# A change to a kernel

A Trainium2 kernel in raw Bass. Each change is traced through the code before it is run; then its result is given, and at the end why.

## The inputs

From the reference program:

~~~python
kernel_name = 'mk_decoder_preln_d4_seqx_r8_226d7c'
~~~

The reference program's inputs, by name, type and shape:

~~~text
x: float32 [8, 128, 256]
ctx_2048: float32 [8, 128, 256]
fside_S2_0: float32 [128]
L0_attn_w_qkv: float32 [384, 256]
L0_attn_w_proj: float32 [256, 256]
L0_attn_q_gain: float32 [16]
L0_ffn_Wr: float32 [32, 256]
L0_ffn_U: float32 [32, 256, 16]
L0_ffn_V: float32 [32, 16, 256]
L0_ffn_attr: float32 [32, 32]
L0_ffn_Wa: float32 [1, 32]
L1_attn_Wq: float32 [256, 256]
L1_attn_Wk: float32 [256, 256]
L1_attn_Wv: float32 [256, 256]
L1_attn_Wo: float32 [256, 256]
L1_attn_bank_weights: float32 [16, 4]
L1_attn_memories: float32 [4, 16, 16, 16]
L1_attn_memory_norms: float32 [4, 16, 16]
L1_xattn_Wq: float32 [256, 256]
L1_xattn_bq: float32 [256]
L1_xattn_Wkv: float32 [256, 512]
L1_xattn_bkv: float32 [512]
L1_xattn_Wp: float32 [256, 256]
L1_xattn_bp: float32 [256]
L1_ffn_gate_W_packed: int32 [2048, 128]
L1_ffn_gate_scales: float32 [2048, 8]
L1_ffn_up_W_packed: int32 [2048, 128]
L1_ffn_up_scales: float32 [2048, 8]
L1_ffn_down_W_packed: int32 [256, 1024]
L1_ffn_down_scales: float32 [256, 64]
L2_attn_w_qkv: float32 [768, 256]
L2_attn_w_out: float32 [256, 256]
L2_attn_b_out: float32 [256]
L2_xattn_k: float32 [16, 256]
L2_ffn_gate_w: float32 [704, 256]
L2_ffn_up_w: float32 [704, 256]
L2_ffn_down_w: float32 [256, 704]
L2_ffn_gate_s: float32 [704]
L2_ffn_up_s: float32 [704]
L2_ffn_down_s: float32 [256]
L3_attn_Wqkv: float32 [768, 256]
L3_attn_WO: float32 [256, 256]
L3_xattn_wq: float32 [256, 256]
L3_xattn_bq: float32 [256]
L3_xattn_wkv: float32 [512, 256]
L3_xattn_bkv: float32 [512]
L3_xattn_wp: float32 [256, 256]
L3_xattn_bp: float32 [256]
L3_ffn_w_ln1: float32 [256]
L3_ffn_wq: float32 [256, 256]
L3_ffn_bq: float32 [256]
L3_ffn_wk: float32 [256, 256]
L3_ffn_bk: float32 [256]
L3_ffn_wv: float32 [256, 256]
L3_ffn_bv: float32 [256]
L3_ffn_wo: float32 [256, 256]
L3_ffn_w_ln2: float32 [256]
L3_ffn_w_router: float32 [256, 8]
L3_ffn_w_gate_e: float32 [8, 256, 176]
L3_ffn_w_up_e: float32 [8, 256, 176]
L3_ffn_w_down_e: float32 [8, 176, 256]
L3_ffn_w_sh_gate: float32 [256, 704]
L3_ffn_w_sh_up: float32 [256, 704]
L3_ffn_w_sh_down: float32 [704, 256]
L3_ffn_w_sh_eg: float32 [256, 1]
~~~

## The kernel

This version passes the check below. Parts that the changes do not touch are left out, as marked.

~~~python
import math
from contextlib import ExitStack
import numpy as np
import concourse.bass as bass
from concourse import mybir
F32 = mybir.dt.float32
BF16 = mybir.dt.bfloat16
I32 = mybir.dt.int32
I16 = mybir.dt.int16
ALU = mybir.AluOpType
ACT = mybir.ActivationFunctionType
AX = mybir.AxisListType
P = 128
NB = 8
E = 256
H = 16
HD = 16
G = 4
TG = G * P
EC = E // P
PARTS = 6
PR = PARTS * HD
# ... lines 23 to 25 left out
BITS = 3
# ... lines 27 to 46 left out
CONSTB = [("identb", P), ("mqk", P), ("mkq", P), ("selh", H * P), ("onesb", P), ("sele", 12 * P)]
def width(pack):
    return sum(w for _, w in pack)
def kernel(**inputs):
# ... lines 51 to 88 left out
        bank=row(a["L1_attn_bank_weights"].reshape(EC, 8, 4).transpose(0, 2, 1)))
# ... lines 90 to 103 left out
    def columns(w):
        return np.concatenate([w, np.zeros(768 - 704, f)]).reshape(6, P).T
    packs["l2f"] = dict(gs=columns(a["L2_ffn_gate_s"]), us=columns(a["L2_ffn_up_s"]), ds=row(a["L2_ffn_down_s"]))
# ... lines 107 to 119 left out
    head = np.arange(H * BITS) // BITS
    cb = dict(identb=np.eye(P), mqk=np.where(p[None] > p[:, None], MASKED, 0),
              mkq=np.where(p[:, None] > p[None], MASKED, 0),
              selh=tall(np.repeat((head[:, None] == np.arange(H)[None]), P, 1).astype(f)), onesb=np.ones((P, P)),
              sele=tall((np.arange(9 * BITS)[:, None] % 9 == expert[None]).astype(f)))
# ... lines 125 to 151 left out
    out = nc.dram_tensor("out", (NB, P, E), F32, kind="ExternalOutput").ap()
# ... lines 153 to 156 left out
def decoder(nc, ap, out):
    with ExitStack() as ctx:
        def sb(name, shape, dt=F32):
            return ctx.enter_context(nc.sbuf_tensor(name, shape, dt))
        const = sb("const", [P, width(PACKS["const"])])
        constb = sb("constb", [P, width(CONSTB)], BF16)
        keep = sb("keep", [P, width(PACKS["keep"])])
        half_at = [0, max(width(PACKS[n]) for n in HALF if HALF[n] == 0)]
        arena = sb("arena", [P, half_at[1] + max(width(PACKS[n]) for n in HALF if HALF[n] == 1)])
        w3 = sb("w3", [P, 2, EC, E])
        aw_row = sb("aw_row", [P, 32])
        bank_w = sb("bank_w", [P, EC, 4, 8])
        v_scale = sb("v_scale", [P, 4])
        log255 = sb("log255", [P, 1])
        half_neg = sb("half_neg", [P, G * 32])
        KTX = sb("KTX", [P, H, NB * P], BF16)
        VX = sb("VX", [P, NB, H, 32], BF16)
        acts = sb("acts", [P, 6, G, E])
        X, XN, HN, CTX = (acts[:, i] for i in range(4))
        XT, CXT = (acts[:, 4 + i].rearrange("p g e -> p (g e)").rearrange("p (c t) -> p c t", c=EC) for i in range(2))
        O = sb("O", [P, G, E])
        scratch = sb("scratch", [P, 3, 2048])
        F, F2, PT = (scratch[:, i] for i in range(3))
        Fh = F.rearrange("p (g h d) -> p g h d", g=G, d=HD)
        F2h = F2.rearrange("p (g h d) -> p g h d", g=G, d=HD)
        V = sb("V", [P, G, H, 32])
        QS = sb("QS", [P, 2, H, PARTS, HD], BF16)
        KS = sb("KS", [P, 2, H, PARTS, HD], BF16)
        QTX = sb("QTX", [P, H, TG], BF16)
        QT, KT = (QTX[:].rearrange("p h t -> p (h t)")[:, i * 2 * H * P:(i + 1) * 2 * H * P]
                  .rearrange("p (a h t) -> p a h t", a=2, h=H) for i in range(2))
        OT = sb("OT", [P, 512])
# ... lines 189 to 198 stand in the diff
        sums = sb("sums", [P, G, H])
        small = sb("small", [P, 16, G * 32])
        mask2 = sb("mask2", [P, G, 32])
        combs = sb("combs", [P, G, BITS, 9], BF16)
        stat = sb("stat", [P, G, 6])
        mv = sb("mv", [P, G, 2])
        rstd = sb("rstd", [P, G])
        PS = ctx.enter_context(nc.psum_tensor("PS", [P, 8, 512], F32))
        f1 = nc.dram_tensor("f1_weights", (F1_CHUNKS, P, CH), F32, kind="Internal").ap()
        def psb(b, n=1):
            return PS[:, b:b + n].rearrange("p b f -> p (b f)").bitcast(BF16)
# ... lines 210 to 218 left out
        def partb(name):
            at = 0
            for n, w in CONSTB:
                if n == name:
                    break
                at += w
            return constb[:, at:at + w]
# ... lines 226 to 230 left out
        ident, identb = part("const", "ident"), partb("identb")
# ... lines 232 to 234 left out
        def S(name):
            if name not in sems:
                sems[name] = ctx.enter_context(nc.semaphore(name))
            return sems[name]
        def step(eng, ins, name):
            counts[name] = counts.get(name, 0) + 1
            ins.then_inc(S(name), 1)
            eng.wait_ge(S(name), counts[name])
        def signal(ins, name):
            counts[name] = counts.get(name, 0) + 1
            ins.then_inc(S(name), 1)
# ... lines 246 to 249 left out
        def split_steps(e, D, src, hi, mid, lo, r):
            n = len(hi.shape) - len(src.shape)
            def over(x, slots):
                return spread(x, 2, slots.shape[2]) if n else x
            first = (lambda s: s[:, :, 0]) if n else (lambda s: s)
            D(e.tensor_copy(hi, over(src, hi)))
            D(e.tensor_tensor(r, src, first(hi), ALU.subtract))
            D(e.tensor_copy(mid, over(r, mid)))
            D(e.tensor_tensor(r, r, first(mid), ALU.subtract))
            return e.tensor_copy(lo, r)
        def split_q(e, D, src, i):
# ... lines 261 to 263 left out
            return split_steps(e, D, src, t[:, :, 0:3], t[:, :, 3:5], t[:, :, 5], r)
        def split_k(e, D, src, i, rest=1):
# ... lines 266 to 268 left out
            D(split_steps(e, D, src, t[:, :, 0], t[:, :, 1], t[:, :, 2], r))
            D(e.tensor_copy(t[:, :, 3:5], t[:, :, 0:2]))
            return e.tensor_copy(t[:, :, 5], t[:, :, 0])
        def quantise(e, D, x, s, rs, amax, levels=127.0):
            D(e.tensor_reduce(amax, x, AX.X, ALU.max, apply_absolute_value=True))
            D(e.tensor_scalar(s, amax, 1.0 / levels, 1e-8, ALU.mult, ALU.max))
            D(e.reciprocal(rs, s))
            over = len(x.shape) - 1
            D(e.tensor_tensor(x, x, spread(rs, over, x.shape[-1]), ALU.mult))
# ... lines 278 to 281 left out
        qtx_flat = QTX[:].rearrange("p h t -> p (h t)").bitcast(F32)
# ... lines 283 to 289 left out
        dve_mem = dict(codes=[words(tail, 0), words(tail, 1)], scales=[words(tail, 2), words(acts_flat, 0)],
                       outs=[words(F, 0, 2), words(F2, 0, 2)], mag=words(qtx_flat, 2), sign=words(qtx_flat, 3),
                       val=words(qtx_flat, 4), over=words(PT, 0))
# ... lines 293 to 298 left out
        def decode(e, D, N, mem, i):
            c16 = mem["over"].bitcast(I16)[:, 0:W]
            mag, sign = mem["mag"].bitcast(I16), mem["sign"].bitcast(I16)
            val, over, factor = (mem[n].bitcast(BF16) for n in ("val", "over", "sign"))
            if e is nc.gpsimd:
# ... lines 304 to 312 left out
                N(e.tensor_scalar(factor, factor, 0.125, 0.5, ALU.mult, ALU.add))
            else:
                D(e.tensor_copy(c16, mem["codes"][i % 2].bitcast(I32)))
                for nib in range(2):
                    N(e.tensor_scalar(words(mag, nib), c16, 4 * nib, 7, ALU.logical_shift_right, ALU.bitwise_and))
                    (D if nib else N)(e.tensor_scalar(words(sign, nib), c16, 4 * nib + 3, 1, ALU.logical_shift_right,
                                                      ALU.bitwise_and))
                N(e.tensor_scalar(factor, sign, -1.0, 0.5, ALU.mult, ALU.add))
            N(e.tensor_scalar(over, mag, 4.0, 0.0, ALU.subtract, ALU.max))
# ... lines 322 to 326 left out
            for nib in range(2):
                v = words(val, nib)
                for m in range(2):
                    o = mem["outs"][i % 2].rearrange("p (r w) -> p r w", r=2)[:, :, m * E + nib * P:m * E + nib * P + P]
                    N(e.tensor_tensor(o, v[:, m * E:(m + 1) * E].rearrange("p (r n) -> p r n", r=2),
                                      sc[:, m * E:(m + 1) * E].rearrange("p (r n) -> p r n", r=2), ALU.mult))
                o = mem["outs"][i % 2][:, nib * W + 2 * E:nib * W + 3 * E]
                ins = e.tensor_tensor(o, v[:, 2 * E:3 * E], sc[:, 2 * E:3 * E], ALU.mult)
                if nib == 0:
                    N(ins)
            return ins
        def pool_pieces(pool, n):
            def Q(ins, name="g_pool"):
# ... lines 340 to 359 left out
        with nc.Block() as block:
# ... lines 361 to 378 left out
            def _(pe):
# ... lines 380 to 420 left out
                for b in range(NB):
# ... lines 422 to 426 left out
                    for h in range(H):
                        mm = pe.transpose(psb(4 * (b % 2), 2)[0:PR, h * P:(h + 1) * P],
                                          KS[:, b % 2, h].rearrange("p s d -> p (s d)"), identb)
                    mm.then_inc(S("p_kt"), 1)
                pe.wait_ge(S("p_vi"), 1)
                for b in range(NB):
                    if b >= 2:
                        pe.wait_ge(S("p_vx"), b - 1)
                    for c in range(4):
                        mm = pe.transpose(psb(2 + b % 2)[:, c * P:(c + 1) * P], VTI[:, c, b * P:(b + 1) * P], identb)
                    mm.then_inc(S("p_vt"), 1)
            @block.scalar
            def _(act):
                def A(ins, name="p_act"):
                    step(act, ins, name)
# ... lines 442 to 444 left out
                for i in range(4):
                    A(act.copy(CAT[:, i // 2, (i % 2) * 512:(i % 2 + 1) * 512], PS[:, 4 + i, :]), "p_ctxT")
                for t in range(8):
                    act.wait_ge(S("p_v"), t + 1)
                    A(act.activation(VT[:, t // 2, (t % 2) * 512:(t % 2 + 1) * 512], PS[:, t % 4, :], ACT.Identity,
                                     bias=pro["bv"][:, t // 2:t // 2 + 1]), "p_vT")
                act.wait_ge(S("p_small"), 1)
                A(act.activation(small[:, 0, 0:32], PS[:, 6, 0:32], ACT.Exp, scale=-1.0), "p_exp")
                act.wait_ge(S("p_bank"), 1)
                A(act.activation(small[:, 1, 0:64], small[:, 1, 0:64], ACT.Exp), "p_exp")
                for b in range(NB):
                    act.wait_ge(S("p_kt"), b + 1)
                    A(act.copy(KTX[0:PR, :, b * P:(b + 1) * P],
                               psb(4 * (b % 2), 2)[0:PR, :].rearrange("p (h t) -> p h t", h=H)), "p_kT")
                for b in range(NB):
                    act.wait_ge(S("p_vt"), b + 1)
                    A(act.copy(VX[:, b].rearrange("p h d -> p (h d)"), psb(2 + b % 2)[:, 0:512]), "p_vx")
# ... lines 462 to 473 left out
            def _(dve):
                def D(ins, name="p_dve"):
                    step(dve, ins, name)
                D(dve.memset(log255[:], math.log(255.0)))
# ... lines 478 to 498 left out
                am, s, rs = small[:, 2, 0:4], small[:, 3, 0:4], small[:, 4, 0:4]
                D(quantise(dve, D, w3n, s, rs, am))
                D(dve.tensor_tensor(w3n, w3n, spread(s, 2, E), ALU.mult), "p_w3q")
                dve.wait_ge(S("p_k"), 1)
                D(dve.tensor_tensor(KA.rearrange("p b h d -> p b (h d)"),
                                    PS[:, 4:8].rearrange("p b (a e) -> p (b a) e", a=2),
                                    spread(pro["bk"], 1, NB), ALU.add), "p_kev")
                am, s, rs = small[:, 5], small[:, 6], small[:, 7]
                KAf = KA.rearrange("p b h d -> p (b h) d")
                D(quantise(dve, D, KAf, s, rs, am))
# ... lines 509 to 515 left out
                D(dve.tensor_reduce(small[:, 8, 0:H].rearrange("p (c h) -> p c h", c=EC), bk, AX.X, ALU.max))
# ... lines 517 to 520 left out
                D(dve.tensor_reduce(small[:, 8, 0:H].rearrange("p (c h) -> p c h", c=EC), bs, AX.X, ALU.add))
# ... lines 522 to 529 left out
                for b in range(NB):
# ... lines 531 to 534 left out
                D(dve.tensor_reduce(small[:, 2, 0:4], VT, AX.X, ALU.max, apply_absolute_value=True))
                D(dve.tensor_scalar(small[:, 3, 0:4], small[:, 2, 0:4], 1.0 / 127.0, 1e-8, ALU.mult, ALU.max))
                D(dve.reciprocal(small[:, 4, 0:4], small[:, 3, 0:4]))
                D(dve.tensor_copy(v_scale[:], small[:, 3, 0:4]))
# ... lines 539 to 543 left out
                def N(ins, name="p_dve"):
                    signal(ins, name)
                for i in range(DVE_PIECES):
                    dve.wait_ge(S(f"f_ld{i % 2}"), 32 * (i // 2 + 1))
                    if i >= 2:
                        dve.wait_ge(S(f"f_st{i % 2}"), 32 * (i // 2))
                    D(decode(dve, D, N, dve_mem, i), "f_out")
# ... lines 551 to 557 stand in the diff
                 "l3a", "l3o", "l3x", "l3p", "h1", "h1o", "h2"]
        T = {n: i for i, n in enumerate(TURNS)}
        BY_NORM = {"l2o": 2, "l3o": 3, "h1o": 5}
        TIN = {n: i for i, n in enumerate(t for t in TURNS if t != "ctx" and t not in BY_NORM)}
        LINEAR = ["l0q", "l0p", "l0h", "l0v", "l1q", "l1m", "l1p", "xq", "xp", "l2q", "l2p", "l3q", "l3p", "yq", "ykv", "yp",
                  "hq", "hp", "hr"]
        L = {n: G * i for i, n in enumerate(LINEAR)}
# ... lines 565 to 573 left out
        def w3d(pk, n, c=EC):
            return packw[pk, n].rearrange("p (c n) -> p c n", c=c)
        toep = QTX[:].rearrange("p h t -> p (h t)").bitcast(F32).rearrange("p (h l) -> p h l", h=H)
        QSf = QS[:].rearrange("p a h s d -> p a h (s d)")
        KSf = KS[:].rearrange("p a h s d -> p a h (s d)")
        selh = partb("selh").rearrange("p (h t) -> p h t", h=H)
# ... lines 580 to 587 stand in the diff
        def by_sequence(tile):
            return tile.rearrange("p c (g t) -> p (c g) t", g=G)
        def conv_of(h):
# ... lines 591 to 601 stand in the diff
                @block.sync
                def _(sp):
                    xv, cv = (ap[n].rearrange("b t e -> t b e") for n in ("x", "ctx"))
                    sp.dma_start(X, xv[:, bass.ds(it * G, G), :]).then_inc(S("ld_x"), 16)
                    sp.dma_start(CTX, cv[:, bass.ds(it * G, G), :]).then_inc(S("ld_c"), 16)
                    def pack(n):
# ... lines 608 to 643 left out
                    sp.dma_start(ov[:, bass.ds(it * G, G), :], X).then_inc(S("st_x"), 16)
                    sp.wait_ge(S("st_x"), 16)
                @block.tensor
                def _(pe):
# ... lines 648 to 685 left out
                    def attention(k):
                        nk, group = KV[k], H // KV[k]
                        def turn_queries(g):
                            n = k * G + g
                            pe.wait_ge(S("a_qs"), n + 1)
                            for s in range(2):
                                if n:
                                    pe.wait_ge(S(f"a_kT{s}"), n)
                                for h in range(8):
                                    mm = pe.transpose(psb(s)[0:PR, h * P:(h + 1) * P], QSf[:, g % 2, 8 * s + h], identb)
                                mm.then_inc(S("a_qt"), 1)
                        def turn_keys(g, s):
# ... lines 698 to 703 left out
                            for h in range(nk // 2):
                                mm = pe.transpose(psb(s)[0:PR, h * P:(h + 1) * P], KSf[:, g % 2, nk // 2 * s + h],
                                                  identb)
                            mm.then_inc(S("a_kt"), 1)
                        def scores_of(c, name, product):
                            if CAUSAL[k]:
                                pe.matmul(PS[:, 4 + c], identb, spread(partb(name), 1, 4), start=True, stop=False,
                                          skip_group_check=True)
                            for j in range(4):
                                a, b = product(4 * c + j)
                                mm = pe.matmul(PS[:, 4 + c, j * P:(j + 1) * P], a, b, start=j == 0 and not CAUSAL[k],
                                               stop=True, skip_group_check=True)
                            return mm
                        def scores(g, chunks):
# ... lines 718 to 721 left out
                            for c in chunks:
                                if n:
                                    pe.wait_ge(S("a_exp"), 4 * (n - 1) + c + 1)
                                scores_of(c, "mqk", lambda h: (QT[0:PR, g % 2, h], KT[0:PR, g % 2, h // group]))\
                                    .then_inc(S("a_s"), 1)
                        def maxima(g):
# ... lines 728 to 731 left out
                            pe.transpose(psb(3)[0:H * BITS, 0:P], NMS[:].rearrange("p h b -> p (h b)"), identb)\
                              .then_inc(S("a_mt"), 1)
                        def scores_turned(g):
                            for c in range(4):
                                pe.wait_ge(S("a_read"), 4 * (k * G + g) + c + 1)
                                scores_of(c, "mkq", lambda h: (KT[0:PR, g % 2, h // group], QT[0:PR, g % 2, h]))
                        def less_maxima(g):
                            pe.wait_ge(S("a_mT"), k * G + g + 1)
                            for c in range(4):
                                for j in range(4):
                                    mm = pe.matmul(PS[:, 4 + c, j * P:(j + 1) * P], selh[:, 4 * c + j], NMT[:],
                                                   start=False, stop=True, skip_group_check=True)
                                mm.then_inc(S("a_st"), 1)
                        def values(g, c):
                            pe.wait_ge(S("a_exp"), 4 * (k * G + g) + c + 1)
                            for j in range(4):
                                h = (4 * c + j) // group
                                mm = pe.matmul(PS[32 * j:32 * j + 32, 3, c * P:(c + 1) * P], V[:, g, h],
                                               PT[:, (4 * c + j) * P:(4 * c + j + 1) * P], start=True, stop=True)
# ... lines 751 to 829 left out
                    mm.then_inc(S("slot"), 1)
# ... lines 831 to 864 left out
                    for g in range(G):
                        pe.wait_ge(S("x_qs"), g + 1)
                        if g >= 2:
                            pe.wait_ge(S("x_qT"), g - 1)
                        for h in range(H):
                            mm = pe.transpose(psb(2 * (g % 2), 2)[0:PR, h * P:(h + 1) * P], QSf[:, g % 2, h], identb)
                        mm.then_inc(S("x_qt"), 1)
# ... lines 872 to 927 stand in the diff
                        if g == 0:
                            pe.wait_ge(S("x_ov"), 4)
                        for c in range(4):
                            mm = pe.transpose(PS[:, 2 + g % 2, c * P:(c + 1) * P], XO[:, c, g * P:(g + 1) * P], ident)
                        mm.then_inc(S("x_ott"), 1)
                    turn("l1o", chunk_of(O))
# ... lines 934 to 1001 left out
                    for g in range(G):
                        mm = pe.transpose(psb(2)[0:9 * BITS, g * P:(g + 1) * P],
                                          combs[:, g].rearrange("p b e -> p (b e)"), identb)
                    mm.then_inc(S("comb_t"), 1)
                    pe.wait_ge(S("comb_T"), 1)
                    for c in range(12):
                        if c >= 4:
                            pe.wait_ge(S(f"cb{c % 2}"), c // 2 - 1)
                        pe.matmul(PS[:, c % 4], partb("sele")[:, c * P:(c + 1) * P], COMB, start=True, stop=True)\
# ... lines 1011 to 1015 left out
                def _(act):
                    def A(ins, name="act"):
                        ins.then_inc(S(name), 1)
                    def turn(name):
                        dst = CXT if name == "ctx" else XT
                        for s in range(2):
                            act.wait_ge(S("t_ps"), 2 * T[name] + s + 1)
                            A(act.copy(dst[:, :, s * 2 * P:(s + 1) * 2 * P],
                                       PS[:, s].rearrange("p (c t) -> p c t", c=EC)), "t_out")
                    def bring_values(k, name, at):
                        nk = KV[k]
                        for g in range(G):
                            act.wait_ge(S("lin"), L[name] + g + 1)
                            A(act.copy(V[:, g, 0:nk, 0:HD], at(g).rearrange("p (h d) -> p h d", d=HD)), "a_v")
                    def attention(k):
                        def bring_queries(g):
                            n = k * G + g
                            for s in range(2):
                                act.wait_ge(S("a_qt"), 2 * n + s + 1)
                                A(act.copy(QT[0:PR, g % 2, 8 * s:8 * s + 8].rearrange("p h t -> p (h t)"),
                                           psb(s)[0:PR, :]), "a_qT")
                        def bring_keys(g):
# ... lines 1038 to 1041 left out
                            A(act.copy(KT[0:PR, g % 2, 0:m].rearrange("p h t -> p (h t)"), psb(0)[0:PR, 0:m * P]), "a_kT0")
                        bring_queries(0)
                        bring_keys(0)
                        for g in range(G):
# ... lines 1046 to 1051 left out
                            for c in range(4):
                                act.wait_ge(S("a_st"), 4 * n + c + 1)
                                A(act.activation(PT[:, c * 512:(c + 1) * 512], PS[:, 4 + c], ACT.Exp), "a_exp")
# ... lines 1055 to 1057 left out
                            A(act.copy(OT[:], PS[:, 3]), "a_ot")
# ... lines 1059 to 1066 left out
                    A(act.activation(small[:, 0], small[:, 0], ACT.Exp), "slot_e")
                    act.wait_ge(S("z_t"), 1)
                    for c in range(4):
                        A(act.copy(ZT[:, c], PS[:, c]), "z_T")
                    turn("l1a")
                    for g in range(G):
                        act.wait_ge(S("sig_m"), g + 1)
                        A(act.activation(HN[:, g], HN[:, g], ACT.Exp), "sig_e")
                    turn("l1s")
                    turn("l1c")
                    turn("l1x")
                    for g in range(G):
                        act.wait_ge(S("x_qt"), g + 1)
                        A(act.copy(QTX[0:PR, :, g * P:(g + 1) * P],
                                   psb(2 * (g % 2), 2)[0:PR, :].rearrange("p (h t) -> p h t", h=H)), "x_qT")
                    def exp_rows(i):
# ... lines 1083 to 1103 stand in the diff
                            at = first + i
                            m = last_rows if i == n - 1 else P
                            act.wait_ge(S("f_gu"), at + 1)
                            gate = PS[0:m, F_UP[i % 2][0]]
                            if at:
                                act.wait_ge(S("f_in"), at)
                            if kind == 1:
                                A(act.activation(tmp[:, 0], gate, ACT.Square), "f_a")
                                act.wait_ge(S("f_c"), at + 1)
                                A(act.activation(tmp[:, 2], tmp[:, 1], ACT.Tanh, scale=0.7978845608028654), "f_b")
                            elif kind == 2:
                                A(act.activation(tmp[0:m, 0], gate, ACT.Tanh, scale=small[0:m, 15, i:i + 1]), "f_a")
                            else:
                                A(act.activation(tmp[0:m, 0], gate, ACT.Tanh, scale=0.5), "f_a")
# ... lines 1118 to 1139 left out
                    A(act.activation(small[:, 0], small[:, 0], ACT.Exp), "rt_e")
                    act.wait_ge(S("comb_t"), 1)
                    act.wait_ge(S("comb_0"), 1)
                    A(act.copy(COMB[0:9 * BITS], psb(2)[0:9 * BITS, 0:TG]), "comb_T")
                    for c in range(0, 12, 2):
                        act.wait_ge(S("cb_ps"), c + 1)
                        A(act.copy(CB[:, c], PS[:, c % 4]), "cb0")
                    ffn(F1_CHUNKS + F2_CHUNKS, F3_CHUNKS, 3, 64)
                @block.gpsimd
                def _(pool):
                    def Q(ins, name="pool"):
                        step(pool, ins, name)
# ... lines 1152 to 1199 left out
                def _(dve):
                    def D(ins, name="dve"):
                        step(dve, ins, name)
                    def N(ins, name="dve"):
                        signal(ins, name)
                    roots = [0]
                    def root_ready(ins):
                        D(ins, "var")
# ... lines 1208 to 1210 left out
                    def add_to_x(g, x, y):
                        N(dve.tensor_tensor(X[:, g], x, y, ALU.add), "x_sum")
                        for i in ([g - 1] if g else []) + ([g] if g == G - 1 else []):
                            dve.wait_ge(S("x_sum"), counts["x_sum"] - (g - i))
                            N(dve.bn_stats(stat[:, i], X[:, i]))
                        have_stats[0] = True
                    def moments(src):
# ... lines 1218 to 1220 left out
                        else:
                            for g in range(G):
                                (D if g == G - 1 else N)(dve.bn_stats(stat[:, g], src[:, g]))
                        for g in range(G):
                            (D if g == G - 1 else N)(dve.bn_aggr(mv[:, g], stat[:, g]))
                    def layer_norm(turn=True):
                        moments(X)
                        root_ready(dve.tensor_scalar(rstd[:], mv[:, :, 1], EPS, None, ALU.add))
                        for g in range(G):
                            (D if g == G - 1 else N)(dve.tensor_scalar(
                                XN[:, g], X[:, g], mv[:, g, 0:1], rstd[:, g:g + 1], ALU.subtract, ALU.mult),
                                "t_in" if turn else "dve")
                    def rms_norm(src, dst, eps, w=None):
# ... lines 1234 to 1237 left out
                        for g in range(G):
                            if w is None:
                                (D if g == G - 1 else N)(dve.tensor_scalar(dst[:, g], src[:, g], rstd[:, g:g + 1], None,
                                                                           ALU.mult), "t_in")
                            else:
                                (D if g == G - 1 else N)(dve.scalar_tensor_tensor(dst[:, g], src[:, g], rstd[:, g:g + 1],
# ... lines 1244 to 1267 left out
                    def attention(k, queries, keys, rotate=None, bring=None):
# ... lines 1269 to 1316 left out
                        for g in range(G):
                            maxima(g)
                            dve.wait_ge(S("a_mt"), k * G + g + 1)
                            D(dve.tensor_copy(NMT[0:H * BITS], psb(3)[0:H * BITS, 0:P]), "a_mT")
# ... lines 1321 to 1334 left out
                    for g in range(G):
# ... lines 1336 to 1338 left out
                        (D if g == G - 1 else N)(dve.tensor_reduce(r20[:, g], F2h[:, g, 0:20], AX.X, ALU.add))
# ... lines 1340 to 1361 left out
                    D(dve.tensor_tensor(X, X, O[:], ALU.add))
                    stage_done()
                    def top2(x, n, where):
                        m8 = [small[:, 3, 8 * g:8 * g + 8] for g in range(G)]
                        def each(f):
                            for g in range(G):
                                (D if g == G - 1 else N)(f(g))
# ... lines 1369 to 1376 left out
                    dve.wait_ge(S("slot"), 1)
# ... lines 1378 to 1383 left out
                    D(dve.tensor_reduce(small[:, 5, 0:G], sc, AX.X, ALU.add))
# ... lines 1385 to 1387 left out
                    D(dve.tensor_reduce(small[:, 5, 0:G], sc, AX.X, ALU.add))
# ... lines 1389 to 1392 left out
                    D(dve.tensor_reduce(small[:, 5, 0:G], s2, AX.X, ALU.add))
# ... lines 1394 to 1415 left out
                    for g in range(G):
                        dve.wait_ge(S("lin"), L["l1m"] + g + 1)
                        for c in range(EC):
# ... lines 1419 to 1422 left out
                            ins = dve.tensor_reduce(HN[:, g, c * P:(c + 1) * P],
                                                    tmp[:, c].rearrange("p (n f) -> p f n", n=4), AX.X, ALU.add)
                            D(ins, "t_in" if c else "dve")
# ... lines 1426 to 1430 left out
                    for g in range(G):
                        dve.wait_ge(S("lin"), L["xq"] + g + 1)
                        (D if g == G - 1 else N)(dve.tensor_tensor(q[:, g], PS[:, 4 + g, 0:E], packw["l1x", "bq"],
                                                                   ALU.add))
                    D(dve.tensor_scalar(F[:, 0:G * E], F[:, 0:G * E], 0.25, None, ALU.mult))
                    qh, scale = heads_of(F[:, 0:G * E]), small[:, 3, 0:G * H]
                    D(quantise(dve, D, qh, scale, small[:, 4, 0:G * H], small[:, 2, 0:G * H]))
                    for g in range(G):
                        D(dve.tensor_tensor(qh[:, g * H:(g + 1) * H], qh[:, g * H:(g + 1) * H],
                                            spread(scale[:, g * H:(g + 1) * H], 2, HD), ALU.mult))
# ... lines 1441 to 1494 stand in the diff
                                            spread(rs[:, g], 2, HD), ALU.mult), "t_in")
                    add_output("xp", bias=packw["l1x", "bp"])
                    stage_done()
                    def ffn(first, n, kind, last_rows=P):
                        for i in range(n):
                            at = first + i
# ... lines 1501 to 1528 left out
                    for g in range(G):
                        ffn_output(0, g, F1_CHUNKS)
                        add_to_x(g, X[:, g], PS[:, 4 + g, 0:E])
                    stage_done()
                    def heads_in(name, scale, bias=None):
                        def bring(g):
                            dve.wait_ge(S("lin"), L[name] + g + 1)
                            qk = F[:, g * 512:(g + 1) * 512]
                            if bias is None:
                                N(dve.tensor_scalar(qk[:, 0:E], PS[:, wide_at(g), 0:E], scale, None, ALU.mult))
                                D(dve.tensor_copy(qk[:, E:], PS[:, wide_at(g), E:]))
                            else:
                                N(dve.tensor_tensor(V[:, g, :, 0:HD], heads_of(PS[:, wide_at(g) + 1, 0:E]),
                                                    heads_of(bias[:, 512:]), ALU.add))
                                D(dve.tensor_tensor(qk, PS[:, wide_at(g)], bias[:, 0:512], ALU.add))
# ... lines 1544 to 1548 left out
                    add_output("l2p", bias=packw["l2a", "bo"])
# ... lines 1550 to 1552 left out
                    for h in range(H):
# ... lines 1554 to 1558 left out
                        N(dve.tensor_reduce(by_sequence(CO)[:, :, 8 * h:8 * h + 8], y.rearrange("p b i j -> p b j i"),
                                            AX.X, ALU.add))
# ... lines 1561 to 1564 left out
                    D(dve.tensor_tensor(X, X, HN, ALU.add))
                    for g in range(G):
                        dve.wait_ge(S("conv_t"), g + 1)
                        add_to_x(g, X[:, g], PS[:, 4 + g, 0:E])
# ... lines 1569 to 1574 left out
                    for g in range(G):
                        ffn_output(1, g, F1_CHUNKS + F2_CHUNKS)
                        N(dve.tensor_tensor(HN[:, g], PS[:, 4 + g, 0:E], packw["l2f", "ds"], ALU.mult))
                    dve.wait_ge(S("dve"), counts["dve"])
                    for g in range(G):
                        add_to_x(g, X[:, g], HN[:, g])
# ... lines 1581 to 1587 left out
                    def quantised(src):
                        am, sc, rs = (small[:, i, 0:G] for i in (2, 3, 4))
                        D(dve.tensor_reduce(am, src, AX.X, ALU.max, apply_absolute_value=True))
                        D(dve.tensor_scalar(sc, am, 1.0 / 127.0, 1e-8, ALU.mult, ALU.max))
                        D(dve.reciprocal(rs, sc))
                        for g0 in (0, 2):
                            for a, b, u, v in ((rs, MAGIC, ALU.mult, ALU.add), (MAGIC, 127.0, ALU.subtract, ALU.min),
                                               (-127.0, sc, ALU.max, ALU.mult)):
                                for g in (g0, g0 + 1):
                                    x, y = (i if isinstance(i, float) else i[:, g:g + 1] for i in (a, b))
                                    (D if g > g0 else N)(dve.tensor_scalar(src[:, g], src[:, g], x, y, u, v),
# ... lines 1599 to 1607 left out
                    def keys_and_values(g):
                        dve.wait_ge(S("lin"), L["ykv"] + g + 1)
                        b = packw["l3x", "bkv"]
                        N(dve.tensor_tensor(V[:, g, :, 0:HD], heads_of(PS[:, 4 + g, E:]), heads_of(b[:, E:]), ALU.add))
# ... lines 1612 to 1614 left out
                    add_output("yp", bias=packw["l3x", "bp"])
# ... lines 1616 to 1624 left out
                    D(dve.tensor_tensor(X, X, XN, ALU.add))
# ... lines 1626 to 1628 left out
                    D(dve.tensor_reduce(small[:, 4, 0:G], lg[:, :, 0:8], AX.X, ALU.max))
# ... lines 1630 to 1632 left out
                    D(dve.tensor_reduce(small[:, 5, 0:G], lg[:, :, 0:8], AX.X, ALU.add))
# ... lines 1634 to 1655 left out
~~~

## The check

Each version is built for the chip and then run in the instruction-level simulator with its race detector on. The run must end, and the outputs must be finite and agree with the reference within bounds. A version can fail by a data race, a semaphore race, a deadlock, NaN or inf, wrong values, a read of memory that it has not written, or a refusal by the build. The simulator fills memory that was never written with NaN and refuses most reads of bytes that still belong to an earlier tile.

## Change 1, to the kernel above

~~~diff
--- before.py
+++ after.py
@@ -189,10 +189,7 @@
         NM = sb("NM", [P, 2, H])
         NMS = sb("NMS", [P, H, BITS], BF16)
         NMT = sb("NMT", [P, P], BF16)
-        XNM = sb("XNM", [P, 2, G])
-        XMR = sb("XMR", [P, G])
-        XMS = sb("XMS", [P, 2, G, BITS], BF16)
-        XMT = sb("XMT", [P, 2, TG], BF16)
+        XNM = sb("XNM", [P, 4, 2])
         res = sb("res", [P, 2, 256])
         ring = sb("ring", [P, RING, CH])
         tmp = sb("tmp", [P, 4, 512])
@@ -551,7 +548,6 @@
                 dve.wait_ge(S("p_vt"), 8)
                 D(dve.memset(V[:], 0.0))
                 N(dve.memset(NMT[:], 0.0))
-                N(dve.memset(XMT[:], 0.0))
                 D(dve.memset(V[:, :, :, HD:HD + 1], 1.0))
         clear()
         TURNS = ["ctx", "l0a", "l0o", "l0f", "l1a", "l1s", "l1c", "l1x", "l1o", "l1f", "l2a", "l2o", "l2x", "l2f",
@@ -580,8 +576,9 @@
         ZT = F2.rearrange("p (c t) -> p c t", c=4)
         CB = scratch[:, 0:3].rearrange("p i f -> p (i f)").rearrange("p (c t) -> p c t", c=12)
         inter = [tmp[:, 3], OT[:]]
-        EX = PT.bitcast(I16).rearrange("p (b k t) -> p b k t", b=4, k=2)[:, 0:2]
-        EXB = PT.bitcast(BF16).rearrange("p (b k t) -> p b k t", b=4, k=2)[:, 2:4]
+        EX = PT.bitcast(I16).rearrange("p (b t) -> p b t", b=4)[:, 0:2]
+        EXT = PT.bitcast(BF16).rearrange("p (b t) -> p b t", b=4)[:, 0:2]
+        EXB = PT.bitcast(BF16).rearrange("p (b t) -> p b t", b=4)[:, 2:4]
         COMB = O[:].rearrange("p g e -> p (g e)").bitcast(BF16)[:, 0:TG]
         XO = F.rearrange("p (c t) -> p c t", c=4)
         KVC = [PT[:, i * 512:(i + 1) * 512].rearrange("p (c f) -> p c f", c=EC) for i in range(2)]
@@ -591,11 +588,11 @@
             b0 = 4 + 2 * (h % 2)
             return PS[:, b0:b0 + 2].rearrange("p b (g f) -> p (b g) f", g=G)[:, :, 0:64]
         CO = F2[:, 0:1024].rearrange("p (c t) -> p c t", c=EC)
-        JUNK = F2.bitcast(BF16)[:, 0:2048].rearrange("p (i f) -> p i f", i=2)
         def wide_at(g):
             return 2 * ((g + 1) % G)
-        ROWS = [2, 6]
-        LEAD = 6
+        SLOTS = 3
+        def slot(i):
+            return PS[:, 2 + 2 * (i % SLOTS):4 + 2 * (i % SLOTS)].rearrange("p b f -> p (b f)")
         F_UP = [(0, 1), (2, 3)]
         with nc.Fori(0, NB // G) as it:
             with nc.Block() as block:
@@ -872,56 +869,41 @@
                     pe.wait_ge(S("x_qT"), G)
                     def rows(i):
                         h, g = divmod(i, G)
-                        if i >= 2:
-                            pe.wait_ge(S("x_ea"), i - 1)
+                        if i >= SLOTS:
+                            pe.wait_ge(S("x_ea"), i - SLOTS + 1)
                         for m in range(2):
-                            mm = pe.matmul(PS[:, ROWS[i % 2] + m], QTX[0:PR, h, g * P:(g + 1) * P],
+                            mm = pe.matmul(slot(i)[:, m * 512:(m + 1) * 512], QTX[0:PR, h, g * P:(g + 1) * P],
                                            KTX[0:PR, h, m * 512:(m + 1) * 512], start=True, stop=True)
                         mm.then_inc(S("x_s"), 1)
-                    def columns(i):
-                        h, q = divmod(i, 4)
-                        if q == 0:
-                            pe.wait_ge(S("x_mT"), h + 1)
-                        for m in range(2):
-                            kb = 2 * q + m
-                            if i:
-                                pe.wait_ge(S("x_eb"), 2 * i + m - 1)
-                            o = PS[:, 4 + m]
-                            pe.matmul(o, KTX[0:PR, h, kb * P:(kb + 1) * P], QTX[0:PR, h], start=True, stop=False)
-                            pe.matmul(o, partb("onesb"), XMT[:, h % 2], start=False, stop=True)\
-                              .then_inc(S("x_st"), 1)
+                    def integers_here(i):
+                        pe.wait_ge(S("x_ba" if i % 2 else "x_bd"), i // 2 + 1)
+                    def turn_integers(i):
+                        pe.wait_ge(S("x_ea"), i + 1)
+                        if i:
+                            integers_here(i - 1)
+                        for kb in range(NB):
+                            mm = pe.transpose(psb(1)[:, kb * P:(kb + 1) * P], EXT[:, i % 2, kb * P:(kb + 1) * P], identb)
+                        mm.then_inc(S("x_t"), 1)
                     def product(i):
-                        h, q = divmod(i, 4)
+                        h, g = divmod(i, G)
                         j, c = h % 4, h // 4
-                        if i and h % 4 == 0 and q == 0:
+                        if i and h % 4 == 0 and g == 0:
                             pe.wait_ge(S("x_ov"), c)
-                        pe.wait_ge(S("x_eb16"), i + 1)
-                        for m in range(2):
-                            kb = 2 * q + m
-                            mm = pe.matmul(PS[32 * j:32 * j + 32, 0], VX[:, kb, h], EXB[:, i % 2, m],
-                                           start=kb == 0, stop=kb == NB - 1, skip_group_check=True)
+                        integers_here(i)
+                        for kb in range(NB):
+                            mm = pe.matmul(PS[32 * j:32 * j + 32, 0, g * P:(g + 1) * P], VX[:, kb, h],
+                                           EXB[:, i % 2, kb * P:(kb + 1) * P], start=kb == 0, stop=kb == NB - 1,
+                                           skip_group_check=True)
                         mm.then_inc(S("x_pv"), 1)
-                    def head_max(h):
-                        pe.wait_ge(S("x_nm"), h + 1)
-                        if h:
-                            pe.wait_ge(S("x_mT"), h)
-                        for g in range(G):
-                            mm = pe.transpose(psb(1)[0:BITS, g * P:(g + 1) * P], XMS[:, h % 2, g], identb)
-                        mm.then_inc(S("x_mt"), 1)
-                    for i in range(LEAD):
+                    for i in range(SLOTS):
                         rows(i)
-                    head_max(0)
-                    for i in range(4 * H):
-                        h, q = divmod(i, 4)
-                        if i + LEAD < 4 * H:
-                            rows(i + LEAD)
-                        columns(i)
-                        if i >= 2:
-                            product(i - 2)
-                        if q == 2 and h + 1 < H:
-                            head_max(h + 1)
-                    product(4 * H - 2)
-                    product(4 * H - 1)
+                    for i in range(G * H):
+                        turn_integers(i)
+                        if i + SLOTS < G * H:
+                            rows(i + SLOTS)
+                        if i:
+                            product(i - 1)
+                    product(G * H - 1)
                     for g in range(G):
                         if g >= 2:
                             pe.wait_ge(S("t_in"), TIN["l1o"] * G + g - 1)
@@ -1083,21 +1065,20 @@
                         h, g = divmod(i, G)
                         act.wait_ge(S("x_m"), i + 1)
                         if i >= 2:
-                            act.wait_ge(S("x_ea"), i - 1)
-                        A(act.activation(JUNK[:, i % 2], PS[:, ROWS[i % 2]:ROWS[i % 2] + 2].rearrange("p b f -> p (b f)"), ACT.Exp,
-                                         bias=XNM[:, h % 2, g:g + 1], accum_out=sums[:, g, h:h + 1]), "x_ea")
-                    def exp_columns(i):
+                            act.wait_ge(S("x_t"), i - 1)
+                        A(act.activation(EX[:, i % 2], slot(i), ACT.Exp, bias=XNM[:, i % 4, 1:2],
+                                         accum_out=sums[:, g, h:h + 1]), "x_ea")
+                    def bring_integers(i):
+                        act.wait_ge(S("x_t"), i + 1)
                         if i >= 2:
-                            act.wait_ge(S("x_eb16"), i - 1)
-                        for m in range(2):
-                            act.wait_ge(S("x_st"), 2 * i + m + 1)
-                            A(act.activation(EX[:, i % 2, m], PS[:, 4 + m], ACT.Exp, bias=log255[:]), "x_eb")
-                    for i in range(LEAD - 1):
-                        exp_rows(i)
-                    for i in range(4 * H):
-                        if i + LEAD - 1 < 4 * H:
-                            exp_rows(i + LEAD - 1)
-                        exp_columns(i)
+                            act.wait_ge(S("x_pv"), i - 1)
+                        A(act.copy(EXB[:, i % 2], psb(1).bitcast(I16)), "x_ba")
+                    exp_rows(0)
+                    for i in range(G * H):
+                        if i + 1 < G * H:
+                            exp_rows(i + 1)
+                        if i % 2:
+                            bring_integers(i)
                     turn("l1o")
                     def ffn(first, n, kind, last_rows=P):
                         for i in range(n):
@@ -1441,54 +1422,34 @@
                         if g >= 2:
                             dve.wait_ge(S("x_qt"), g - 1)
                         D(split_q(dve, D, qh[:, g * H:(g + 1) * H], g % 2), "x_qs")
-                    def head_max(i):
-                        h, g = divmod(i, G)
+                    def row_max(i):
                         dve.wait_ge(S("x_s"), i + 1)
-                        D(dve.tensor_reduce(XNM[:, h % 2, g:g + 1], PS[:, ROWS[i % 2]:ROWS[i % 2] + 2]
-                                            .rearrange("p b f -> p (b f)"), AX.X, ALU.max, negate=True), "x_m")
-                    def split_max(h):
-                        if h >= 2:
-                            dve.wait_ge(S("x_mt"), h - 1)
-                        m = XMS[:, h % 2]
-                        D(split_steps(dve, D, XNM[:, h % 2], m[:, :, 0], m[:, :, 1], m[:, :, 2], XMR[:]), "x_nm")
+                        if i >= 4:
+                            dve.wait_ge(S("x_ea"), i - 3)
+                        D(dve.tensor_reduce(XNM[:, i % 4, 0:1], slot(i), AX.X, ALU.max, negate=True))
+                        N(dve.tensor_scalar(XNM[:, i % 4, 1:2], XNM[:, i % 4, 0:1], math.log(255.0), None, ALU.add), "x_m")
+                    def bring_integers(i):
+                        dve.wait_ge(S("x_t"), i + 1)
+                        if i >= 2:
+                            dve.wait_ge(S("x_pv"), i - 1)
+                        N(dve.tensor_copy(EXB[:, i % 2], psb(1).bitcast(I16)), "x_bd")
                     def bring_output(c):
                         dve.wait_ge(S("x_pv"), 16 * (c + 1))
-                        D(dve.tensor_scalar(XO[:, c], PS[:, 0], v_scale[:, c:c + 1], None, ALU.mult), "x_ov")
-                    def integers(i):
-                        dve.wait_ge(S("x_eb"), 2 * i + 2)
-                        if i >= 2:
-                            dve.wait_ge(S("x_pv"), i - 1)
-                        ins = dve.tensor_copy(EXB[:, i % 2].rearrange("p k t -> p (k t)"),
-                                              EX[:, i % 2].rearrange("p k t -> p (k t)"))
-                        ins.then_inc(S("x_eb16"), 1)
-                    def bring_max(h):
-                        if h >= 2:
-                            dve.wait_ge(S("x_st"), 8 * (h - 1))
-                        dve.wait_ge(S("x_mt"), h + 1)
-                        D(dve.tensor_copy(XMT[0:BITS, h % 2], psb(1)[0:BITS, 0:TG]), "x_mT")
-                    for i in range(LEAD):
-                        head_max(i)
-                        if i == G - 1:
-                            split_max(0)
-                    bring_max(0)
-                    for i in range(4 * H):
-                        h, q = divmod(i, 4)
-                        if q == 3 and h + 1 < H:
-                            bring_max(h + 1)
-                        if i + LEAD < 4 * H:
-                            head_max(i + LEAD)
-                            if (i + LEAD) % 4 == 3:
-                                split_max((i + LEAD) // 4)
-                        if i:
-                            integers(i - 1)
-                        if h and h % 4 == 0 and q == 1:
-                            bring_output(h // 4 - 1)
-                    integers(4 * H - 1)
+                        N(dve.tensor_scalar(XO[:, c], PS[:, 0], v_scale[:, c:c + 1], None, ALU.mult), "x_ov")
+                    row_max(0)
+                    row_max(1)
+                    for i in range(G * H):
+                        if i + 2 < G * H:
+                            row_max(i + 2)
+                        if i % 2 == 0:
+                            bring_integers(i)
+                        if i > 16 and i % 16 == 1:
+                            bring_output(i // 16 - 1)
                     bring_output(3)
                     rs = small[:, 2, 0:G * H].rearrange("p (g h) -> p g h", g=G)
                     dve.wait_ge(S("x_ea"), G * H)
                     D(dve.reciprocal(rs, sums[:]))
-                    D(dve.tensor_scalar(rs, rs, 1.0 / 255.0, 1e-8, ALU.mult, ALU.max))
+                    D(dve.tensor_scalar(rs, rs, 1e-8, None, ALU.max))
                     for g in range(G):
                         dve.wait_ge(S("x_ott"), g + 1)
                         D(dve.tensor_tensor(heads_of(O[:, g]), PS[:, 2 + g % 2].rearrange("p (h d) -> p h d", d=32)[:, :, 0:HD],
~~~

### Trace

1. The hunks, in order.
- Hunk 1 removes XMR, XMS and XMT and reshapes XNM to [P, 4, 2].
- Hunk 2 removes the memset of XMT.
- Hunk 3 views PT as four blocks of 1024 two-byte elements: EX (I16) and EXT (BF16) on blocks 0 and 1, EXB on blocks 2 and 3.
- Hunk 4 removes JUNK, ROWS and LEAD and adds `slot(i)`: banks 2-3, 4-5, 6-7.
- Hunk 5 (TensorE): `rows` writes `slot(i)`; `turn_integers` transposes EXT into bank 1; `product` writes a 128-column piece of bank 0. Semaphores x_ea, x_s, x_t, x_ba, x_bd, x_pv, x_ov.
- Hunk 6 (ScalarE): `exp_rows` writes EX with `accum_out`; `bring_integers` copies bank 1 to EXB for odd i.
- Hunk 7 (VectorE): `row_max`, `bring_integers` for even i, `bring_output` under N, and the clamp on rs without the factor 1/255.

2. Shapes and operands. PT holds 2048 fp32, so 4096 two-byte elements, 1024 a block. `slot(i)` is 1024 fp32 and matches `EX[:, i % 2]`. `psb(1)` is 1024 bf16, filled by eight transposes of 128 columns. KTX has 8 × 128 = 1024 keys. Each `rows` matmul writes 512 columns of one bank. The I16 view of PSUM is only read, and the Trainium skill (PSUM — Partial Sum Buffer) allows both engines to read any dtype at element alignment. SBUF use shrinks. The operands are legal.

3. Slot reuse. rows(3) reuses banks 2-3 after `x_ea >= 1`. exp_rows(0) waited for `x_m >= 1`, which follows the completed reduce under D. So the VectorE read, the ScalarE read and the next TensorE write of a slot form a chain. rows(63) waits for x_ea 61, the exp of i = 60, same slot 0. Do rows(0..2) meet earlier users? `pe.wait_ge(S("x_qT"), G)` covers banks 0 to 3. Banks 4 to 7 were read by the `xq` bias adds, which complete under D before x_qs and therefore before x_qT.

4. XNM. row_max(i) writes row i % 4 after `x_ea >= i - 3`, the exp of i − 4, the last reader of column 1. Is the rewrite of column 0 ordered after the earlier `tensor_scalar` read under N? That instruction raised x_m, exp(i − 4) waited for it, and row_max(i) waits for that exp. The chain holds for i = 4 (x_ea 1) and i = 63 (x_ea 60).

5. EX and bank 1. exp_rows(i) overwrites block i % 2 after `x_t >= i - 1`, the transposes of i − 2. turn_integers(i) reads it after `x_ea >= i + 1`. It overwrites bank 1 after `integers_here(i - 1)`: i = 1 waits x_bd 1, i = 2 waits x_ba 1, i = 63 waits x_bd 32, the thirty-second even copy. Only one engine reads bank 1 per trip, after `x_t >= i + 1`. No two engines meet there.

6. EXB. The copy for i waits `x_pv >= i - 1`, the product of i − 2, and product(i) waits `integers_here(i)`; product(63) waits x_ba 32. Could the first copies meet `split_q` scratch? All of split_q ends under D before x_qs, which precedes rows(0).

7. Is there a cycle? TensorE: rows 0-2, turn(0), rows(3), turn(1), rows(4), product(0), turn(2). ScalarE: exp0, exp1, exp2, bring(1), exp3, exp4, bring(3). VectorE: max0, max1, max2, bring(0), max3, max4, bring(2). turn(1) needs exp1 and bring(0), which needs x_t 1. exp2 needs x_t 1 and max2. turn(2) needs bring(1), which needs x_t 2. bring(3) needs x_t 4 and x_pv 2; turn(3) needs exp3 and bring(2), and bring(2) follows max4, which needs rows(4), already issued. product(1) is issued in trip 2. Each wait points to earlier work.

8. bring_output. product(16) runs in trip 17, after turn(17) and rows(20), and waits `x_ov >= 1`. VectorE issues bring_output(0) at i = 17 after max19, whose rows(19) went out in trip 16. It waits x_pv 16, product(15), also trip 16. turn(17) needs bring(16), which stands earlier on VectorE. The calls are i = 17, 33, 49 and the final one, so x_ov reaches 4 for the printed wait. Bank 0 is read between product(15) and product(16) only. XO lies in F, whose earlier VectorE users all ended under D. After the last N, the next instructions touch rs and sums only.

9. Written-bits in bank 0. For head 0, g = 0 opens with `start=True` on columns 0-127 of quadrant 0 and finishes kb = 7 before g = 1 starts. The same page says that a first matmul clears bits over bank × quadrant but leaves data, so the finished columns keep their values. The groups are never open together.

10. Do integers survive the transpose? The exp is exp(s − max + ln 255), in [0, 255], written as I16. Read as bf16, patterns 1 to 127 are subnormals and 128 to 255 are the smallest normals; none is NaN. The PSUM page states that a transpose writes the input dtype uncast and that a two-byte one never accumulates, with each element at its own address for unit-step even runs, as here. This supports a bit move. On flushing of subnormals in a transpose the Trainium skill does not say.

11. Normalisation. Before: sums held Σexp, and rs = max(1/(255·Σ), 1e-8). Now the bias includes ln 255. The Trainium skill (ScalarE activation tables: per-element evaluation and per-set limits) says the accumulator adds the fp32 results, so sums = 255·Σ unrounded and rs = max(1/(255·Σ), 1e-8), the same value. Layout: EXB block kb is [keys, queries of g], and VX[:, kb, h] is [keys, 32], so the output columns g·128 match `XO[:, c, g * P:(g + 1) * P]`. The reciprocal waits `x_ea >= 64`.

12. Removed blocks. x_mT, x_eb, x_st, x_eb16, x_nm and x_mt leave with both their waits and their increments. The removed ScalarE wait on x_ea guarded JUNK only. New semaphores are x_t, x_ba and x_bd, three against six removed. How semaphores are cleared per trip is left out. The final transposes into banks 2-3 follow x_ov 4, hence product(63) and every exp. In `turn("l1o")`, banks 0 and 1 are written after t_in, which follows x_ott, x_ov and both last copies.

13. Could a wait be met by different increments? Each new semaphore has one incrementing engine and in-order instructions: x_ba ScalarE, x_bd VectorE, x_t TensorE.

14. Weighing. No race, cycle or illegal operand was found. The riskiest new access is the read of EX as bf16 in `turn_integers`: its order is closed by `pe.wait_ge(S("x_ea"), i + 1)`, and its value rests on the uncast transpose. If small patterns were flushed, or the sum were taken after rounding, wrong values would result. The forecast is a pass.

Verdict before the run: it passes the check (chance of passing: 77 in 100).

### Result

The version passed the check.

## Why change 1 passed

A near version failed with a data race:

~~~text
PsumBankConflict: PSUM bank conflict (core 0): DVE READ(PS) and the earlier Activation READ(PS) both use PSUM bank 1, partitions 0-31, and nothing orders them: the earlier instruction is Activation instruction #160 and engine DVE is only synchronized with Activation instructions through #158.
Prior Instruction I-7309 : ACT TensorCopy wait:S[x_t]>=1 out=[dt.bfloat16@scratch_set+11008:[[12288, 128], [1, 256]]] in=[dt.int16@PS_set+1792:[[8192, 128], [1, 256]]]  update:S[x_ba]++1
Current Instruction I-9420 : DVE TensorCopy wait:S[x_t]>=1 out=[dt.bfloat16@scratch_set+10240:[[12288, 128], [1, 768]]] in=[dt.int16@PS_set+1024:[[8192, 128], [1, 768]]]  update:S[x_bd]++1
~~~

From that version to this one (the hunks that bear on the fault; one other is left out):

~~~diff
--- before.py
+++ after.py
@@ -592,5 +592,4 @@
             return 2 * ((g + 1) % G)
         SLOTS = 3
-        BY_DVE = 6 * P
         def slot(i):
             return PS[:, 2 + 2 * (i % SLOTS):4 + 2 * (i % SLOTS)].rearrange("p b f -> p (b f)")
@@ -877,9 +876,10 @@
                                            KTX[0:PR, h, m * 512:(m + 1) * 512], start=True, stop=True)
                         mm.then_inc(S("x_s"), 1)
+                    def integers_here(i):
+                        pe.wait_ge(S("x_ba" if i % 2 else "x_bd"), i // 2 + 1)
                     def turn_integers(i):
                         pe.wait_ge(S("x_ea"), i + 1)
                         if i:
-                            pe.wait_ge(S("x_bd"), i)
-                            pe.wait_ge(S("x_ba"), i)
+                            integers_here(i - 1)
                         for kb in range(NB):
                             mm = pe.transpose(psb(1)[:, kb * P:(kb + 1) * P], EXT[:, i % 2, kb * P:(kb + 1) * P], identb)
@@ -1074,10 +1073,11 @@
                         if i >= 2:
                             act.wait_ge(S("x_pv"), i - 1)
-                        A(act.copy(EXB[:, i % 2, BY_DVE:], psb(1)[:, BY_DVE:].bitcast(I16)), "x_ba")
+                        A(act.copy(EXB[:, i % 2], psb(1).bitcast(I16)), "x_ba")
                     exp_rows(0)
                     for i in range(G * H):
                         if i + 1 < G * H:
                             exp_rows(i + 1)
-                        bring_integers(i)
+                        if i % 2:
+                            bring_integers(i)
                     turn("l1o")
                     def ffn(first, n, kind, last_rows=P):
@@ -1433,5 +1433,5 @@
                         if i >= 2:
                             dve.wait_ge(S("x_pv"), i - 1)
-                        N(dve.tensor_copy(EXB[:, i % 2, 0:BY_DVE], psb(1)[:, 0:BY_DVE].bitcast(I16)), "x_bd")
+                        N(dve.tensor_copy(EXB[:, i % 2], psb(1).bitcast(I16)), "x_bd")
                     def bring_output(c):
                         dve.wait_ge(S("x_pv"), 16 * (c + 1))
@@ -1442,5 +1442,6 @@
                         if i + 2 < G * H:
                             row_max(i + 2)
-                        bring_integers(i)
+                        if i % 2 == 0:
+                            bring_integers(i)
                         if i > 16 and i % 16 == 1:
                             bring_output(i // 16 - 1)
~~~

The weak place is PSUM bank 1, which `turn_integers` fills and two engines empty. The deciding rule comes from the Trainium skill (PSUM — Partial Sum Buffer): two engines on one bank × quadrant at once collide, even when both only read and the columns are disjoint. The message applies that rule.

The near version split each trip's copy at `BY_DVE = 6 * P`. I-9420 (VectorE) read 768 elements from `PS_set+1024`, and I-7309 (ScalarE) read 256 from `PS_set+1792`, which is 1024 + 768. Each waited only for `S[x_t]>=1`, so nothing ordered one after the other.

Here one engine copies the whole bank in each trip: `if i % 2: bring_integers(i)` on ScalarE and `if i % 2 == 0:` on VectorE. The order runs through TensorE. VectorE's copy 0 raises x_bd to 1. `turn_integers(1)` waits for that in `integers_here(i - 1)`, and its last transpose raises x_t to 2. ScalarE's copy 1 waits `act.wait_ge(S("x_t"), i + 1)`, which is 2. The count `i // 2 + 1` matches copies made every second trip: `turn_integers(63)` waits for x_bd 32.

The run shows that the integers cross the bf16 transpose closely enough for the check in the simulator. On a chip this is not run.

The trace in hindsight. Step 5 decided it: one reader of bank 1 per trip, chained through `integers_here(i - 1)` and x_t. Step 14 ranked the EXT read as riskiest, whereas the near run failed on the bank 1 reads.

Step 8 is false as written: "Bank 0 is read between product(15) and product(16) only". `bring_output` reads it four times, after products 15, 31, 47 and 63.

Step 6 rested on left-out lines of `split_q` for its scratch, and step 12 on TensorE's left-out `turn` for the t_in wait.

The pass shows that the doubts of steps 10 and 14, flushed subnormals and a rounded sum, do not take the outputs beyond the bounds of the check in the simulator; the chip is not run.

To carry over. When a change shares the emptying of PSUM between ScalarE and VectorE, list the readers per bank × quadrant and find the semaphore chain from one engine's read to the other's. A common wait on the producer does not order them, and disjoint columns of one bank still collide.
